# A change to a kernel

A Trainium2 kernel in Tile for eight cores. Each change is traced through the code before it is run; then its result is given, and at the end why.

## The inputs

From the reference program:

~~~python
kernel_name = 'mk_sandwich_d1_jaxref_r8_531cce'
~~~

The reference program's inputs, by name, type and shape, before any split over the cores:

~~~text
L0_attn_x: bfloat16 [4, 1024, 128]
L0_attn_wq: bfloat16 [128, 32]
L0_attn_bq: bfloat16 [32]
L0_attn_wqc: bfloat16 [32, 0]
L0_attn_bqc: bfloat16 [0]
L0_attn_wqr: bfloat16 [128, 128]
L0_attn_bqr: bfloat16 [128]
L0_attn_wkv: bfloat16 [128, 32]
L0_attn_bkv: bfloat16 [32]
L0_attn_wkr: bfloat16 [128, 128]
L0_attn_bkr: bfloat16 [128]
L0_attn_wkc: bfloat16 [32, 0]
L0_attn_bkc: bfloat16 [0]
L0_attn_wv: bfloat16 [32, 128]
L0_attn_bv: bfloat16 [128]
L0_attn_wo: bfloat16 [128, 128]
L0_attn_bo: bfloat16 [128]
L0_ffn_ln_scale: bfloat16 [128]
L0_ffn_ln_bias: bfloat16 [128]
L0_ffn_gate_w: bfloat16 [8, 128]
L0_ffn_Wg: bfloat16 [8, 128, 256]
L0_ffn_Wu: bfloat16 [8, 128, 256]
L0_ffn_Wd: bfloat16 [8, 256, 128]
L0_ffn_sWg: bfloat16 [128, 256]
L0_ffn_sWu: bfloat16 [128, 256]
L0_ffn_sWd: bfloat16 [256, 128]
~~~

## The kernel

This version passes the check below.

~~~python
import math
import numpy as np
import ml_dtypes
import concourse.bass as bass
import concourse.tile as tile
from concourse import mybir
F32 = mybir.dt.float32
BF16 = mybir.dt.bfloat16
ACT = mybir.ActivationFunctionType
ALU = mybir.AluOpType
NE = 8
SCALE = 1.0 / math.sqrt(8.0)
def input_shard_spec():
    return {"L0_attn_x": (("core_a", "core_b"), None, None)}
def _tables():
    inv = 1.0 / 10000.0 ** (np.arange(0, 128, 2, dtype=np.float32) / 128)
    ang = np.arange(1024, dtype=np.float32)[:, None] * inv[None, :]
    emb = np.concatenate([ang, ang], axis=-1)
    cos = np.cos(emb).T.astype(np.float32)
    sin = np.sin(emb).T.astype(np.float32)
    sin[:64] *= -1.0
    cs = np.stack([cos, sin], axis=1)
    own = cs.reshape(128, 2, 4, 2, 2, 64)
    csk = cs.reshape(128, 2, 4, 256)
    csm = np.stack([np.concatenate([csk, own[:, :, :, :, h, :].reshape(128, 2, 4, 128)], axis=3).transpose(0, 2, 1, 3)
                    for h in range(2)])
    i = np.arange(128)[:, None] % 64
    k = np.arange(128)[None, :]
    ml = np.stack([np.where((k - 64 * h >= 1) & (np.minimum(k - 64 * h - 1, 63) == i), -30000.0, 0.0) for h in range(2)])
    mr = (i >= np.arange(64)[None, :]).astype(np.float32)
    dm = np.concatenate([ml, np.stack([mr, mr])], axis=2)
    bf = ml_dtypes.bfloat16
    return csm.astype(bf), dm.astype(bf)
def kernel(tc, ins, outs):
    nc = tc.nc
    out = outs[0]
    g = {k: ins["L0_" + k] for k in (
        "attn_x", "attn_wqr", "attn_bqr", "attn_wkv", "attn_bkv", "attn_wkr", "attn_bkr",
        "attn_wv", "attn_bv", "attn_wo", "attn_bo", "ffn_ln_scale", "ffn_ln_bias",
        "ffn_gate_w", "ffn_Wg", "ffn_Wu", "ffn_Wd", "ffn_sWg", "ffn_sWu", "ffn_sWd")}
    x = g["attn_x"]
    csm_np, dm_np = _tables()
    csm_d = nc.inline_tensor(csm_np, name="csm_tab")
    dm_d = nc.inline_tensor(dm_np, name="dm_tab")
    idb_d = nc.inline_tensor(np.eye(128).astype(ml_dtypes.bfloat16), name="idb_tab")
    idf_d = nc.inline_tensor(np.eye(128).astype(np.float32), name="idf_tab")
    pm = np.zeros((128, 8), np.float32)
    for p in range(128):
        pm[p, (p // 8) % 8] = 1.0
    pm_d = nc.inline_tensor(np.repeat(pm[:, :, None], 128, axis=2).astype(ml_dtypes.bfloat16), name="pm_tab")
    half = nc.sync.partition_id() % 2
    half_pe = nc.tensor.partition_id() % 2
    from contextlib import ExitStack
    with ExitStack() as es:
        cst = es.enter_context(tc.sbuf_pool(name="cst", bufs=1))
        wrk = es.enter_context(tc.sbuf_pool(name="wrk", bufs=2))
        hpool = es.enter_context(tc.sbuf_pool(name="hp", bufs=4))
        ppool = es.enter_context(tc.sbuf_pool(name="pp", bufs=8))
        big = es.enter_context(tc.psum_pool(name="big", bufs=2))
        accp = es.enter_context(tc.psum_pool(name="accp", bufs=1))
        gup = es.enter_context(tc.psum_pool(name="gup", bufs=2))
        sml = es.enter_context(tc.psum_pool(name="sml", bufs=1))
        def T(shape, dt, name):
            return cst.tile(shape, dt, name=name)
        xk = T([128, 8, 128], BF16, "xk")
        xr = x[0].rearrange("(j p) e -> p j e", p=128)
        idb = T([128, 128], BF16, "idb")
        wk = T([128, 192], BF16, "wk")
        wq = T([128, 192], BF16, "wq")
        csm = T([128, 4, 2, 384], BF16, "csm")
        brow = T([128, 4, 192], BF16, "brow")
        oneb = T([128, 256], BF16, "oneb")
        rowb = T([10, 128], BF16, "rowb")
        wkv = T([128, 128], BF16, "wkv")
        wv = T([128, 128], BF16, "wv")
        xo = T([128, 4, 128], BF16, "xo")
        dm = T([128, 192], BF16, "dm")
        pmk = T([128, 8, 128], BF16, "pmk")
        idf = T([128, 128], F32, "idf")
        wob = T([128, 128], BF16, "wob")
        bo1 = T([1, 128], BF16, "bo1")
        vz = T([128, 8, 4, 160], BF16, "vz")
        epsc = T([128, 1], F32, "epsc")
        dum = T([128, 1], F32, "dum")
        EN = mybir.EngineType
        ends = {}
        def later(inst, eng):
            tc.add_manual_dep(inst.ins, ends[eng].ins.name, NOSYNC, reason="after the head")
            return inst
        NOSYNC = mybir.DependencyInfo(mybir.DependencyClass.NoSync, mybir.DependencyReason.DATA)
        with tc.manual_schedule(engines={EN.DVE, EN.PE, EN.Activation, EN.Pool}):
            nc.vector.memset(epsc[:], 1e-5)
            nc.vector.memset(oneb[:], 1.0)
            nc.gpsimd.memset(brow[:].bitcast(F32), 0.0)
            nc.gpsimd.memset(wkv[:], 0.0)
            nc.gpsimd.memset(wv[:], 0.0)
            dps = sml.tile([128, 512], F32, name="dps", tag="sml")
            nc.tensor.matmul(dps[:, 0:128], lhsT=oneb[:, 0:128], rhs=oneb[:].rearrange("p (a w) -> p a w", a=2)[:, bass.ds(half_pe, 1), :], start=True, stop=True)
            for n in range(22):
                nc.tensor.matmul(dps[:, 0:256], lhsT=oneb[:, 0:128], rhs=oneb[:], start=True, stop=True)
            for j in range(8):
                nc.vector.memset(vz[:, j].bitcast(F32), 0.0)
            mhalf = T([128, 8], F32, "mhalf")
            nc.gpsimd.memset(mhalf[:], -0.5)
            nc.sync.dma_start(out=xk[:, 0:2, :], in_=xr[:, 0:2, :])
            nc.scalar.activation(dum[:], epsc[:], ACT.Gelu)
            nc.sync.dma_start(out=xk[:, 2:4, :], in_=xr[:, 2:4, :])
            nc.sync.dma_start(out=wk[:, 0:128], in_=g["attn_wkr"][:, :])
            nc.gpsimd.dma_start(out=brow[0:1, 0, 0:128], in_=g["attn_bkr"][:].unsqueeze(0))
            nc.gpsimd.dma_start(out=brow[0:1, 1, 0:128], in_=g["attn_bqr"][:].unsqueeze(0))
            nc.sync.dma_start(out=wq[:, 0:128], in_=g["attn_wqr"][:, :])
            nc.scalar.dma_start(out=xk[:, 4:8, :], in_=xr[:, 4:8, :])
            nc.scalar.dma_start(out=idb[:], in_=idb_d[:, :])
            nc.gpsimd.dma_start(out=brow[0:1, 2, 0:32], in_=g["attn_bkv"][:].unsqueeze(0))
            nc.gpsimd.dma_start(out=brow[0:1, 3, 0:128], in_=g["attn_bv"][:].unsqueeze(0))
            nc.sync.dma_start(out=csm[:, 0], in_=csm_d[bass.ds(half, 1), :, 0].squeeze(0))
            nc.scalar.dma_start(out=wkv[:, 0:32], in_=g["attn_wkv"][:, :])
            nc.sync.dma_start(out=csm[:, 1], in_=csm_d[bass.ds(half, 1), :, 1].squeeze(0))
            nc.sync.dma_start(out=wv[0:32, :], in_=g["attn_wv"][:, :])
            nc.sync.dma_start(out=pmk[:], in_=pm_d[:, :, :])
            nc.sync.dma_start(out=csm[:, 2:4], in_=csm_d[bass.ds(half, 1), :, 2:4].squeeze(0))
            nc.sync.dma_start(out=dm[:], in_=dm_d[bass.ds(half, 1), :, :].squeeze(0))
            nc.sync.dma_start(out=wob[:], in_=g["attn_wo"][:, :])
            nc.sync.dma_start(out=bo1[:], in_=g["attn_bo"][:].unsqueeze(0))
            nc.sync.dma_start(out=rowb[0:8, :], in_=g["ffn_gate_w"][:, :])
            nc.sync.dma_start(out=rowb[8:9, :], in_=g["ffn_ln_scale"][:].unsqueeze(0))
            nc.sync.dma_start(out=rowb[9:10, :], in_=g["ffn_ln_bias"][:].unsqueeze(0))
            xov = x[0].rearrange("(c a h r) e -> h a r c e", a=2, h=2, r=64)
            for a in range(2):
                nc.sync.dma_start(out=xo[64 * a:64 * a + 64, :, :], in_=xov[bass.ds(half, 1), a].squeeze(0))
            nc.sync.dma_start(out=idf[:], in_=idf_d[:, :])
            WG = T([128, 9, 256], BF16, "WG")
            WU = T([128, 9, 256], BF16, "WU")
            WD = T([128, 9, 2, 128], BF16, "WD")
            nc.sync.dma_start(out=WG[:, 8, :], in_=g["ffn_sWg"][:, :])
            nc.sync.dma_start(out=WU[:, 8, :], in_=g["ffn_sWu"][:, :])
            nc.sync.dma_start(out=WD[:, 8], in_=g["ffn_sWd"][:, :].rearrange("(i p) d -> p i d", p=128))
            nc.sync.dma_start(out=WG[:, 0:8, :], in_=g["ffn_Wg"].rearrange("n e i -> e n i"))
            nc.sync.dma_start(out=WU[:, 0:8, :], in_=g["ffn_Wu"].rearrange("n e i -> e n i"))
            for i in range(2):
                nc.sync.dma_start(out=WD[:, 0:8, i, :], in_=g["ffn_Wd"][:, 128 * i:128 * i + 128, :].rearrange("n p d -> p n d"))
            st = T([128, 8, 6], F32, "st")
            mv = T([128, 8, 2], F32, "mv")
            rs = T([128, 8], F32, "rs")
            sd = T([128, 8], F32, "sd")
            xn = T([128, 8, 128], BF16, "xn")
            xnT = T([128, 8, 128], BF16, "xnT")
            xnv = xnT[:].rearrange("p j (h r) -> p j h r", h=2)
            kq = T([128, 4, 384], BF16, "kq")
            qz = T([128, 8, 512], BF16, "qz")
            ckv = T([128, 1024], BF16, "ckv")
            gelus = []
            slow = [False]
            kqm = T([128, 3, 384], BF16, "kqm")
            kqx = T([128, 3], F32, "kqx")
            hb = T([128, 16], BF16, "hb")
            gflag = T([1, 1], mybir.dt.int32, "gflag")
            def bound():
                later(nc.vector.tensor_tensor(kqm[:, 0:2], kq[:, 0:2, :], kq[:, 2:4, :], ALU.max), "DVE")
                nc.vector.tensor_tensor(kqm[:, 2], kqm[:, 0], kqm[:, 1], ALU.max)
                nc.vector.reduce_max(kqx[:], kqm[:, 2].rearrange("p (n w) -> p n w", w=128), axis=mybir.AxisListType.X)
                later(nc.gpsimd.memset(hb[:], 0.0), "Pool")
                for i in range(2):
                    later(nc.gpsimd.tensor_copy(hb[64 * i:64 * i + 64, 8 * i:8 * i + 8], pmk[64 * i:64 * i + 64, :, 0]), "Pool")
                nc.vector.tensor_scalar(kqx[:], kqx[:], 1.0e15, 0.25, ALU.min, ALU.max)
                nc.gpsimd.tensor_tensor(yb[0][:, 128:130], kqx[:, 0:2], kqx[:, 2:3].to_broadcast([128, 2]), ALU.mult)
            def verdict():
                bd = sml.tile([16, 16], F32, name="bd", tag="sml")
                nc.tensor.matmul(bd[:], lhsT=hb[:], rhs=ev[0][:, :, 128:130], start=True, stop=True)
                over = wrk.tile([16, 16], F32, name="over")
                cnt = wrk.tile([16, 1], F32, name="cnt")
                nc.vector.tensor_scalar(over[:], bd[:], 60.0 * math.sqrt(8.0), None, ALU.is_gt)
                nc.vector.reduce_sum(cnt[:], over[:], axis=mybir.AxisListType.X)
                tot = sml.tile([1, 1], F32, name="tot", tag="sml")
                nc.tensor.matmul(tot[:], lhsT=cnt[:], rhs=ones[0:16, 0:1], start=True, stop=True)
                nc.vector.tensor_copy(gflag[:], tot[:])
            def st_stats(s):
                for j in (2 * s, 2 * s + 1):
                    nc.vector.bn_stats(st[:, j, :], xk[:, j, :])
                for j in (2 * s, 2 * s + 1):
                    nc.vector.bn_aggr(mv[:, j, :], st[:, j, :])
                sl = slice(2 * s, 2 * s + 2)
                nc.vector.tensor_scalar(sd[:, sl], mv[:, sl, 1], 1e-5, None, ALU.add)
                ends["Pool"] = nc.gpsimd.tensor_tensor(rs[:, sl], sd[:, sl], mhalf[:, 0:2], ALU.pow)
            tps = {}
            def st_norm(s):
                sl = slice(2 * s, 2 * s + 2)
                tp = tps[s] = gup.tile([128, 2, 128], BF16, name="tp", tag="gu")
                for i in range(2):
                    j = 2 * s + i
                    nc.vector.tensor_scalar(xn[:, j, :], xk[:, j, :], mv[:, j, 0:1], rs[:, j:j + 1], ALU.subtract, ALU.mult)
                    nc.tensor.transpose(tp[:, i, :], xn[:, j, :], idb[:])
            Ms, vvs, ts = {}, {}, {}
            def st_xnT(s):
                nc.scalar.copy(xnT[:, 2 * s:2 * s + 2, :], tps[s][:])
            def st_mm(s):
                M = Ms[s] = big.tile([128, 2, 512], F32, name="M", tag="big")
                for i in (1, 0):
                    for (w_, n, c0, wd, rhs) in ((wk, 0, 0, 256, xnT[:, 2 * s:2 * s + 2, :]),
                                                 (wq, 1, 256, 128, xnv[:, 2 * s:2 * s + 2, bass.ds(half_pe, 1), :])):
                        o = M[:, i, c0:c0 + wd]
                        nc.tensor.matmul(o, lhsT=w_[:, 64 * i:64 * i + 128], rhs=rhs, start=True, stop=False)
                        nc.tensor.matmul(o, lhsT=brow[:, n, 64 * i:64 * i + 128], rhs=oneb[:, 0:wd], start=False, stop=True)
                for i in range(2):
                    nc.tensor.matmul(M[:, i, 384:512], lhsT=wkv[:], rhs=xnT[:, 2 * s + i, :], start=True, stop=False)
                    nc.tensor.matmul(M[:, i, 384:512], lhsT=brow[:, 2, 0:128], rhs=oneb[:, 0:128], start=False, stop=True)
            def st_bt(s):
                bt = wrk.tile([128, 384], BF16, name="bt")
                t1 = wrk.tile([128, 384], BF16, name="t1")
                t2 = wrk.tile([128, 384], BF16, name="t2")
                ts[s] = t1, t2
                nc.scalar.copy(bt[:], Ms[s][:, 1, 0:384])
                nc.gpsimd.tensor_tensor(t2[:], bt[:], csm[:, s, 1, :], ALU.mult)
            def st_t1(s):
                nc.vector.tensor_tensor(ts[s][0][:], Ms[s][:, 0, 0:384], csm[:, s, 0, :], ALU.mult)
            def st_add(s):
                nc.vector.tensor_add(ts[s][0][:], ts[s][0][:], ts[s][1][:])
            def st_kq(s):
                gelus.append(nc.scalar.activation(kq[:, s, :], ts[s][0][:], ACT.Gelu))
            def st_ckv(s):
                gelus.append(nc.scalar.activation(ckv[:, 256 * s:256 * s + 256].rearrange("p (i k) -> p i k", i=2), Ms[s][:, :, 384:512], ACT.Gelu))
            def st_qz(s):
                nc.vector.tensor_tensor(qz[:, :, 128 * s:128 * s + 128], kq[:, s, 256:384].unsqueeze(1).to_broadcast([128, 8, 128]), pmk[:], ALU.mult)
            def st_v(s):
                if s % 2 == 0:
                    pool_, tag_ = ((accp, "acc"), (sml, "sml"))[s // 2]
                    vvs[s] = pool_.tile([128, 2, 2, 128], F32, name="vv", tag=tag_)
                    vvs[s + 1] = vvs[s]
                for i in range(2):
                    j = 2 * s + i
                    ends["PE"] = nc.tensor.matmul(vvs[s][:, s % 2, i, :], lhsT=ckv[:, 128 * j:128 * j + 128], rhs=wv[:], start=True, stop=True)
            def st_vz(s):
                for i in range(2):
                    j = 2 * s + i
                    ends["DVE"] = nc.vector.tensor_copy(vz[:, j].rearrange("p r (m w) -> p r m w", w=40)[:, :, :, 0:8],
                                          vvs[s][:, s % 2, i, :].rearrange("p (r m d) -> p r m d", r=4, m=4))
            def fill(n):
                for _ in range(n):
                    nc.tensor.matmul(dps[:, 0:256], lhsT=oneb[:, 0:128], rhs=oneb[:], start=True, stop=True)
            st_stats(0)
            nc.gpsimd.tensor_copy(wk[:, 128:192], wk[:, 0:64])
            nc.gpsimd.tensor_copy(brow[0:1, 0:2, 128:192], brow[0:1, 0:2, 0:64])
            st_stats(1)
            nc.gpsimd.tensor_copy(wq[:, 128:192], wq[:, 0:64])
            st_stats(2)
            st_norm(0)
            st_xnT(0)
            fill(2)
            st_stats(3)
            st_norm(1)
            st_xnT(1)
            st_mm(0)
            st_norm(2)
            st_bt(0)
            st_xnT(2)
            st_mm(1)
            st_norm(3)
            st_t1(0)
            st_bt(1)
            st_xnT(3)
            st_ckv(0)
            st_add(0)
            st_t1(1)
            st_kq(0)
            st_mm(2)
            st_v(0)
            st_bt(2)
            st_add(1)
            st_qz(0)
            st_ckv(1)
            st_kq(1)
            st_t1(2)
            st_mm(3)
            st_v(1)
            st_bt(3)
            st_add(2)
            st_qz(1)
            st_ckv(2)
            st_kq(2)
            st_t1(3)
            st_vz(0)
            st_add(3)
            st_ckv(3)
            st_kq(3)
            st_qz(2)
            st_v(2)
            st_v(3)
            st_vz(1)
            st_qz(3)
            st_vz(2)
            st_vz(3)
        em = T([128, 4, 32], BF16, "em")
        ones = T([128, 128], F32, "ones")
        ebase = T([128, 8], F32, "ebase")
        mr8 = T([128, 4, 8], F32, "mr8")
        later(nc.gpsimd.memset(em[:], 0.0), "Pool")
        for m in range(4):
            later(nc.gpsimd.memset(em[:, m, 8 * m:8 * m + 8], 1.0), "Pool")
        later(nc.gpsimd.memset(ones[:], 1.0), "Pool")
        later(nc.gpsimd.memset(ebase[:], math.e), "Pool")
        later(nc.gpsimd.memset(mr8[:], 3.0e38), "Pool")
        wst = T([128, 6], F32, "wst")
        wmv = T([128, 2], F32, "wmv")
        wo32 = T([128, 128], F32, "wo32")
        bo32 = T([1, 128], F32, "bo32")
        colb = T([128, 10], F32, "colb")
        gws = T([128, 8], F32, "gws")
        gwl = T([128, 8], F32, "gwl")
        gcb = T([128, 8], F32, "gcb")
        bst = T([1, 6], F32, "bst")
        bob = T([128, 128], F32, "bob")
        bmv = T([1, 2], F32, "bmv")
        bvc = T([128, 1], F32, "bvc")
        def consts():
            later(nc.vector.bn_stats(wst[:], wob[:]), "DVE")
            nc.vector.bn_aggr(wmv[:], wst[:])
            nc.vector.tensor_scalar(wo32[:], wob[:], wmv[:, 0:1], None, ALU.subtract)
            later(nc.vector.bn_stats(bst[:], bo1[:]), "DVE")
            nc.vector.bn_aggr(bmv[:], bst[:])
            nc.vector.tensor_scalar(bo32[:], bo1[:], bmv[:, 0:1], None, ALU.subtract)
            cb_ps = sml.tile([128, 10], BF16, name="cb_ps", tag="sml")
            later(nc.tensor.transpose(cb_ps[:], rowb[:], idb[0:10, 0:10]), "PE")
            nc.vector.tensor_copy(colb[:], cb_ps[:])
            bc_ps = sml.tile([128, 1], F32, name="bc_ps", tag="sml")
            later(nc.tensor.matmul(bc_ps[:], lhsT=brow[:, 3, 0:128], rhs=oneb[:, 0:1], start=True, stop=True), "PE")
            nc.vector.tensor_copy(bvc[:], bc_ps[:])
            bw_ps = sml.tile([1, 128], F32, name="bw_ps", tag="sml")
            nc.tensor.matmul(bw_ps[:], lhsT=bvc[:], rhs=wo32[:], start=True, stop=True)
            nc.vector.tensor_add(bo32[:], bo32[:], bw_ps[:])
            bb_ps = sml.tile([128, 128], F32, name="bb_ps", tag="sml")
            nc.tensor.matmul(bb_ps[:], lhsT=ones[0:1, :], rhs=bo32[:], start=True, stop=True)
            nc.vector.tensor_copy(bob[:], bb_ps[:])
            nc.vector.tensor_scalar(gws[:], colb[:, 0:8], colb[:, 8:9], None, ALU.mult)
            nc.vector.tensor_scalar(gwl[:], colb[:, 0:8], colb[:, 9:10], None, ALU.mult)
            gc_ps = sml.tile([128, 8], F32, name="gc_ps", tag="sml")
            nc.tensor.matmul(gc_ps[:], lhsT=ones[:], rhs=gwl[:], start=True, stop=True)
            nc.vector.tensor_copy(gcb[:], gc_ps[:])
        yb = [T([128, 130 if c == 0 else 128], BF16, f"yb{c}") for c in range(4)]
        ev = [T([128, 8, 130 if c == 0 else 128], BF16, f"ev{c}") for c in range(4)]
        ysl = T([128, 4, 128], BF16, "ysl")
        evs = T([128, 8, 512], BF16, "evs")
        ccs = ExitStack()
        es.callback(ccs.close)
        cc = ccs.enter_context(tc.collective(replica_groups=[list(range(8))], shared_outs=[e_[:] for e_ in ev], sems=4))
        ov = out.rearrange("b (c a h r) e -> c a h r b e", a=2, h=2, r=64)
        def share(c):
            inc = cc.remote_dma_broadcast_einops(ev[c][:], yb[c][:], remote_sem=cc.sems[c], repeat="R p f -> S p R f")
            cc.wait_inc(cc.sems[c], inc, acquire=[ev[c][:]])
            if c < 3:
                stores(c, ev[c][:, :, 0:128])
        def stores(c, src):
            for a in range(2):
                for h in range(2):
                    eng = nc.scalar if c == 3 and a == 1 else nc.sync
                    eng.dma_start(out=ov[c, a, h], in_=src[64 * a:64 * a + 64].rearrange("r (b h) e -> r h b e", h=2)[:, h])
        def groups_of(c):
            per_m = [[(m, j, 2 * c if j <= 2 * c else 2 * c + 1, 128 if j <= 2 * c else 64) for j in range(2 * c + 2)] for m in range(4)]
            if c == 0:
                gs = [per_m[0] + per_m[1], per_m[2] + per_m[3]]
            elif c == 1:
                gs = per_m
            elif c == 2:
                gs = []
                for h in range(2):
                    gs += [per_m[2 * h][0:4], per_m[2 * h + 1][0:4], per_m[2 * h][4:6] + per_m[2 * h + 1][4:6]]
            else:
                gs = []
                for m in range(4):
                    gs += [per_m[m][0:4], per_m[m][4:8]]
            res = []
            for gr in gs:
                o, lst = 0, []
                for (m, j, q0, w) in gr:
                    lst.append((m, j, q0, w, o))
                    o += w
                res.append((lst, o))
            return res
        def emit_scores(c, lst, W):
            Ps = []
            for rp in range(2):
                S = big.tile([128, 2, 512], F32, name="S", tag="big")
                P = ppool.tile([128, 2, 512], BF16, name="P")
                for (m, j, q0, w, off) in lst:
                    for i in range(2):
                        pe(nc.tensor.matmul(S[:, i, off:off + w],
                                            lhsT=kq[64 * i:64 * i + 64, j // 2, 128 * (j % 2):128 * (j % 2) + 128],
                                            rhs=qz[64 * i:64 * i + 64, 4 * rp + m, 64 * q0:64 * q0 + w], start=True, stop=(j < 2 * c),
                                            skip_group_check=True))
                    if j >= 2 * c:
                        for i in range(2):
                            pe(nc.tensor.matmul(S[:, i, off:off + 64], lhsT=dm[64 * i:64 * i + 64, 0:128], rhs=dm[64 * i:64 * i + 64, 128:192],
                                                start=False, stop=True, skip_group_check=True))
                exps.append(nc.scalar.activation(P[:, :, 0:W], S[:, :, 0:W], ACT.Exp, scale=SCALE))
                ei = exps[-1]
                if c == 0:
                    for gi_ in gelus:
                        tc.add_manual_dep(ei.ins, gi_.ins.name, mybir.DependencyInfo(mybir.DependencyClass.NoSync, mybir.DependencyReason.DATA),
                                          reason="table order")
                Ps.append(P)
                yield Ps
        accs, started = {}, {}
        last_pe = [None]
        exps = []
        pe_order = [True]
        def pe(inst):
            if pe_order[0]:
                if last_pe[0] is not None:
                    tc.add_manual_dep(inst.ins, last_pe[0].ins.name, NOSYNC, reason="PE order")
                last_pe[0] = inst
            return inst
        def emit_av(c, lst, Ps, last):
            if c not in accs:
                accs[c] = accp.tile([128, 2, 128], F32, name="acc", tag="acc")
                started[c] = [False] * 4
            acc = accs[c]
            for idx, (m, j, q0, w, off) in enumerate(lst):
                c0 = 64 * (q0 - 2 * c)
                for t in range(2):
                    for r in range(4):
                        lw = vz[:, j, r, 32 * m:32 * m + 32] if t == 0 else em[:, m, :]
                        pe(nc.tensor.matmul(acc[32 * r:32 * r + 32, t, c0:128], lhsT=lw, rhs=Ps[r % 2][:, r // 2, off:off + w],
                                            start=not started[c][r], stop=(last and idx == len(lst) - 1 and t == 1),
                                            skip_group_check=True))
                        started[c][r] = True
        def ln_stats(src, name):
            s6 = wrk.tile([128, 6], F32, name=name + "s6")
            m2 = wrk.tile([128, 2], F32, name=name + "m2")
            v = wrk.tile([128, 1], F32, name=name + "v")
            r_ = wrk.tile([128, 1], F32, name=name + "r")
            nc.vector.bn_stats(s6[:], src)
            nc.vector.bn_aggr(m2[:], s6[:])
            nc.vector.tensor_scalar(v[:], m2[:, 1:2], 1e-5, None, ALU.add)
            nc.gpsimd.tensor_tensor(r_[:], v[:], mhalf[:, 0:1], ALU.pow)
            return m2, r_
        fs = {}
        work = []
        finals = []
        def front(c, src, f):
            m2, r_ = ln_stats(src, "a")
            yield
            x1 = f["x1"] = wrk.tile([128, 128], F32, name="x1")
            nc.vector.scalar_tensor_tensor(x1[:], in0=src, scalar=r_[:], in1=xo[:, c, :], op0=ALU.mult, op1=ALU.add)
            m1, r1 = ln_stats(x1[:], "b")
            yield
            xf = f["xf"] = wrk.tile([128, 128], F32, name="xf")
            (nc.gpsimd if c < 3 else nc.vector).tensor_scalar(xf[:], x1[:], m1[:, 0:1], r1[:], ALU.subtract, ALU.mult)
            rv = wrk.tile([128, 1], F32, name="rv")
            r2 = f["r2"] = wrk.tile([128, 1], F32, name="r2")
            nc.gpsimd.tensor_tensor(rv[:], r1[:], r1[:], ALU.mult)
            nc.gpsimd.tensor_tensor(rv[:], rv[:], m1[:, 1:2], ALU.mult)
            nc.gpsimd.tensor_scalar(rv[:], rv[:], 1.0, 1e-5, ALU.mult, ALU.add)
            nc.gpsimd.tensor_tensor(r2[:], rv[:], mhalf[:, 0:1], ALU.pow)
            yield
        def project(oT):
            a_ps = sml.tile([128, 128], F32, name="a_ps", tag="sml")
            pe(nc.tensor.matmul(a_ps[:], lhsT=oT[:], rhs=wo32[:], start=True, stop=True))
            a_sb = wrk.tile([128, 128], F32, name="a_sb")
            nc.vector.tensor_add(a_sb[:], a_ps[:], bob[:])
            return a_sb
        def logits(c, f):
            lg = f["lg"] = wrk.tile([128, 8], F32, name="lg")
            t8 = f["t8"] = wrk.tile([128, 8], F32, name="t8")
            lg_ps = f["lg_ps"]
            nc.vector.scalar_tensor_tensor(lg[:], in0=lg_ps[:], scalar=f["r2"][:], in1=gcb[:], op0=ALU.mult, op1=ALU.add)
            nc.vector.max(t8[:], lg[:])
        def select(c, f):
            nsel = f["nsel"] = wrk.tile([128, 8], F32, name="nsel")
            nc.vector.tensor_copy(mr8[:, c, 0:2], f["t8"][:, 0:2])
            nc.vector.match_replace(out=nsel[:], in_to_replace=mr8[:, c, :], in_values=f["lg"][:], imm_value=3.0e38)
        def weights(f, ex, z):
            w = f["w"] = wrk.tile([128, 8], F32, name="w")
            s2 = wrk.tile([128, 1], F32, name="s2")
            nc.vector.scalar_tensor_tensor(w[:], in0=f["nsel"][:], scalar=3.0e38, in1=ex[:], op0=ALU.is_equal, op1=ALU.mult)
            nc.vector.reduce_sum(s2[:], w[:], axis=mybir.AxisListType.X)
            nc.vector.scalar_tensor_tensor(s2[:], in0=z[:], scalar=1e-5, in1=s2[:], op0=ALU.mult, op1=ALU.add)
            nc.vector.reciprocal(s2[:], s2[:])
            nc.vector.tensor_scalar(w[:], w[:], s2[:], None, ALU.mult)
        def guarded():
            slow[0] = True
            del work[:], tq[:], hq[:], finals[:]
            neg = T([128, 256], F32, "neg")
            msk = T([128, 2, 128], mybir.dt.uint32, "msk")
            mps = gup.tile([128, 512], F32, name="mps", tag="gu")
            nc.vector.memset(neg[:], -1.0e37)
            nc.vector.memset(msk[0:64, 1, :], 1)
            nc.vector.memset(msk[64:128, 0, :], 0)
            for a in range(2):
                nc.tensor.matmul(mps[64 * a:64 * a + 64, 0:128], lhsT=dm[64 * a:64 * a + 64, 128:192], rhs=dm[64 * a:64 * a + 64, 0:128], start=True, stop=True)
                nc.vector.tensor_scalar(msk[64 * a:64 * a + 64, a, :], mps[64 * a:64 * a + 64, 0:128], -1.0, None, ALU.is_lt)
            for c in range(4):
                nk = 2 * c + 2
                op = sml.tile([128, 2, 128], F32, name="oa_s", tag="sml")
                for m in range(4):
                    for r in range(4):
                        i, m8 = r // 2, 4 * (r % 2) + m
                        S = big.tile([128, 1024], F32, name="S_s", tag="big")
                        for s in range(c + 1):
                            nc.tensor.matmul(S[:, 256 * s:256 * s + 256], lhsT=qz[64 * i:64 * i + 64, m8, 128 * c:128 * c + 128],
                                             rhs=kq[64 * i:64 * i + 64, s, 0:256], start=True, stop=True)
                        nc.vector.copy_predicated(S[:, 256 * c:256 * c + 256], msk[:].rearrange("p a k -> p (a k)"), neg[:])
                        mx = wrk.tile([128, 1], F32, name="mx_s")
                        nc.vector.reduce_max(mx[:], S[:, 0:128 * nk], axis=mybir.AxisListType.X)
                        nc.vector.tensor_scalar(mx[:], mx[:], -SCALE, None, ALU.mult)
                        Pq = wrk.tile([128, 1024], BF16, name="P_s")
                        nc.scalar.activation(Pq[:, 0:128 * nk], S[:, 0:128 * nk], ACT.Exp, scale=SCALE, bias=mx[:])
                        pt = gup.tile([128, 8, 128], BF16, name="pt_s", tag="gu")
                        for j in range(nk):
                            nc.tensor.transpose(pt[:, j, :], Pq[:, 128 * j:128 * j + 128], idb[:])
                        Pk = wrk.tile([128, 8, 128], BF16, name="Pk_s")
                        nc.scalar.copy(Pk[:, 0:nk], pt[:, 0:nk])
                        for t in range(2):
                            for j in range(nk):
                                lw = vz[:, j, r, 32 * m:32 * m + 32] if t == 0 else em[:, m, :]
                                nc.tensor.matmul(op[32 * r:32 * r + 32, t, :], lhsT=lw, rhs=Pk[:, j, :], start=(m == 0 and t == 0 and j == 0),
                                                 stop=(m == 3 and t == 1 and j == nk - 1), skip_group_check=True)
                oa = wrk.tile([128, 2, 128], F32, name="oa")
                nc.vector.tensor_copy(oa[:], op[:])
                for _ in chain(c, oa):
                    pass
                while work or tq or hq:
                    unit_experts()
                while finals:
                    step(finals)
            with tc.collective(replica_groups=[list(range(8))], shared_outs=[evs[:]], sems=1) as c2:
                inc = c2.remote_dma_broadcast_einops(evs[:], ysl[:].rearrange("p c e -> p (c e)"), remote_sem=c2.sems[0], repeat="R p f -> S p R f")
                c2.wait_inc(c2.sems[0], inc, acquire=[evs[:]])
            for c in range(3):
                stores(c, evs[:, :, 128 * c:128 * c + 128])
            nc.vector.tensor_copy(ev[3][:], evs[:, :, 384:512])
        def chain(c, oa):
            f = fs[c] = {}
            rden = wrk.tile([128, 128], F32, name="rden")
            oT = wrk.tile([128, 128], F32, name="oT")
            nc.vector.reciprocal(rden[:, 0:64], oa[:, 1, 0:64])
            yield
            yield
            nc.vector.reciprocal(rden[:, 64:128], oa[:, 1, 64:128])
            nc.gpsimd.tensor_mul(oT[:], oa[:, 0, :], rden[:])
            yield
            yield
            yield
            yield
            yield
            a_sb = project(oT)
            fr = front(c, a_sb[:], f)
            next(fr)
            yield
            yield
            next(fr)
            yield
            yield
            next(fr)
            yield
            yield
            yield
            yield
            yield
            yield
            xfp = sml.tile([128, 128], F32, name="xfp", tag="sml")
            pe(nc.tensor.transpose(xfp[:], f["xf"][:], idf[:]))
            xfT = wrk.tile([128, 128], F32, name="xfT")
            xfb = f["xfb"] = wrk.tile([128, 128], BF16, name="xfb")
            nc.vector.tensor_copy(xfT[:], xfp[:])
            nc.vector.tensor_copy(xfb[:], xfT[:])
            yield
            work.extend((c, e) for e in (8, 0, 1, 2, 3, 4, 5, 6, 7))
            f["fo"] = [wrk.tile([128, 128], F32, name=f"fo{n}") for n in range(2)]
            f["used"] = [False, False]
            yield
            lg_ps = f["lg_ps"] = sml.tile([128, 8], F32, name="lg_ps", tag="sml")
            pe(nc.tensor.matmul(lg_ps[:], lhsT=xfT[:], rhs=gws[:], start=True, stop=True))
            logits(c, f)
            nmx = wrk.tile([128, 1], F32, name="nmx")
            nc.vector.tensor_scalar(nmx[:], f["t8"][:, 0:1], -1.0, None, ALU.mult)
            select(c, f)
            yield
            ex = wrk.tile([128, 8], F32, name="ex")
            z = wrk.tile([128, 1], F32, name="z")
            nc.scalar.activation(ex[:], f["lg"][:], ACT.Exp, bias=nmx[:], accum_out=z[:])
            yield
            yield
            yield
            weights(f, ex, z)
            yield
        def add_y(f, n, e, y):
            fo, used = f["fo"][n], f["used"]
            if e == 8:
                nc.vector.tensor_copy(fo[:], y)
            elif not used[n]:
                nc.vector.tensor_scalar(fo[:], y, f["w"][:, e:e + 1], None, ALU.mult)
            else:
                nc.vector.scalar_tensor_tensor(fo[:], in0=y, scalar=f["w"][:, e:e + 1], in1=fo[:], op0=ALU.mult, op1=ALU.add)
            used[n] = True
        def down(y, h_, e_):
            for i in range(2):
                pe(nc.tensor.matmul(y, lhsT=h_[:, 128 * i:128 * i + 128], rhs=WD[:, e_, i, :], start=(i == 0), stop=(i == 1)))
        def gate_up(o, c, e):
            for k_, W_ in ((0, WG), (1, WU)):
                for i in range(2):
                    pe(nc.tensor.matmul(o[:, 256 * k_ + 128 * i:256 * k_ + 128 * i + 128], lhsT=W_[:, e, 128 * i:128 * i + 128], rhs=fs[c]["xfb"][:],
                                        start=True, stop=True))
        def final(c):
            f = fs[c]
            fo = f["fo"][0]
            if f["used"][1]:
                nc.vector.tensor_add(fo[:], fo[:], f["fo"][1][:])
            m3, r3 = ln_stats(fo[:], "c")
            yield
            eng = nc.gpsimd if c < 3 else nc.vector
            eng.tensor_scalar(fo[:], fo[:], m3[:, 0:1], r3[:], ALU.subtract, ALU.mult)
            eng.tensor_add(ysl[:, c] if slow[0] else yb[c][:, 0:128], fo[:], f["x1"][:])
            if not slow[0]:
                share(c)
            yield
        tq, hq = [], []
        def unit_experts():
            new, y = None, None
            if work:
                c, e = work.pop(0)
                gu = gup.tile([128, 512], F32, name="gu", tag="gu")
                gate_up(gu, c, e)
                th = hpool.tile([128, 256], BF16, name="th")
                nc.scalar.activation(th[:], gu[:, 0:256], ACT.Tanh, scale=0.5)
                new = (c, e, gu, th)
            if hq:
                c2, e2, h2 = hq.pop(0)
                y = sml.tile([128, 128], F32, name="y1", tag="sml")
                down(y[:], h2, e2)
            if tq:
                product()
            if y is not None:
                add_y(fs[c2], 0, e2, y[:])
                if e2 == 7:
                    finals.append(final(c2))
            if new:
                tq.append(new)
        def product():
            c1, e1, gu1, th1 = tq.pop(0)
            h1 = hpool.tile([128, 256], BF16, name="h1")
            nc.vector.scalar_tensor_tensor(h1[:], in0=th1[:], scalar=1.0, in1=gu1[:, 0:256], op0=ALU.add, op1=ALU.mult)
            nc.vector.scalar_tensor_tensor(h1[:], in0=h1[:], scalar=0.5, in1=gu1[:, 256:512], op0=ALU.mult, op1=ALU.mult)
            hq.append((c1, e1, h1))
        def step(q):
            while q:
                try:
                    return next(q[0]) or 0
                except StopIteration:
                    q.pop(0)
            return 0
        sets = [(c, lst, W, gi == len(groups_of(c)) - 1) for c in range(4) for gi, (lst, W) in enumerate(groups_of(c))]
        consts()
        bound()
        avq = []
        cq = []
        def flush_av(u):
            if avq and (u is None or avq[0][0] <= u):
                _, c, lst, Ps, last = avq.pop(0)
                emit_av(c, lst, Ps, last)
                if last and c < 3:
                    oa = wrk.tile([128, 2, 128], F32, name="oa")
                    nc.vector.tensor_copy(oa[:], accs[c][:])
                    cq.append(chain(c, oa))
        EN = mybir.EngineType
        u = 0
        for (c, lst, W, lastg) in sets:
            for rp, Ps in enumerate(emit_scores(c, lst, W)):
                flush_av(u)
                step(cq)
                step(cq)
                unit_experts()
                step(finals)
                u += 1
            h = (len(lst) + 1) // 2
            avq.append((u + 1, c, lst[:h], Ps, False))
            avq.append((u + 2, c, lst[h:], Ps, lastg))
        while avq:
            flush_av(None)
        while cq:
            step(cq)
        pe_order[0] = False
        with tc.manual_schedule(engines={EN.DVE, EN.PE, EN.Activation, EN.Pool}):
            def tail_experts(c, items, slots):
                f = fs[c]
                pairs = [items[i:i + 2] for i in range(0, len(items), 2)]
                ys = []
                slots = list(slots)
                def new_y():
                    slots.append(slots.pop(0))
                    pool_, tag_ = slots[-1]
                    return pool_.tile([128, 2, 128], F32, name="y", tag=tag_)
                def load(pair):
                    gu = big.tile([128, 2, 512], F32, name="gu2", tag="big")
                    for _ in range(dummies[0]):
                        nc.tensor.matmul(gu[:, 0, :], lhsT=qz[:, 0, 0:128], rhs=qz[:, 1, :], start=True, stop=True)
                    for n, e in enumerate(pair):
                        gate_up(gu[:, n], c, e)
                    th = hpool.tile([128, 2, 256], BF16, name="th2")
                    nc.scalar.activation(th[:, 0:len(pair)], gu[:, 0:len(pair), 0:256], ACT.Silu)
                    return pair, gu, th
                def sums():
                    for n, e, y in ys.pop(0):
                        add_y(f, n, e, y)
                nxt = load(pairs.pop(0)) if pairs else None
                yield
                mine = [h for h in hq if h[0] == c]
                if mine:
                    y = new_y()
                    for n, (_, e_, h_) in enumerate(mine):
                        down(y[:, n, :], h_, e_)
                    ys.append([(n, e_, y[:, n, :]) for n, (_, e_, h_) in enumerate(mine)])
                while nxt:
                    pair, gu, th = nxt
                    n2 = len(pair)
                    nxt = load(pairs.pop(0)) if pairs else None
                    h1 = hpool.tile([128, 2, 256], BF16, name="h2")
                    nc.vector.tensor_mul(h1[:, 0:n2], th[:, 0:n2], gu[:, 0:n2, 256:512])
                    y = new_y()
                    for n, e in enumerate(pair):
                        down(y[:, n, :], h1[:, n], e)
                    yield
                    while len(ys) == 1 and "w" not in f:
                        yield True
                    if ys:
                        sums()
                        yield
                    ys.append([(n, e, y[:, n, :]) for n, e in enumerate(pair)])
                while "w" not in f:
                    yield True
                while ys:
                    sums()
                yield from final(c)
            def tail_chain(c, warm):
                f = fs[c] = {}
                rden = wrk.tile([128, 128], F32, name="rden")
                oT = wrk.tile([128, 128], F32, name="oT")
                oa = accs[c]
                nc.vector.reciprocal(rden[:, 0:64], oa[:, 1, 0:64])
                nc.vector.reciprocal(rden[:, 64:128], oa[:, 1, 64:128])
                nc.vector.tensor_mul(oT[:], oa[:, 0, :], rden[:])
                warm(3)
                a_sb = project(oT)
                d = accp.tile([128, 512], F32, name="dps", tag="acc")
                def busy(n):
                    for _ in range(n):
                        nc.tensor.matmul(d[:], lhsT=qz[:, 0, 0:128], rhs=qz[:, 1, :], start=True, stop=True)
                busy(2)
                for n, _ in enumerate(front(c, a_sb[:], f)):
                    if n == 0:
                        verdict()
                    yield 1
                    busy(2)
                xfp = sml.tile([128, 128], F32, name="xfp", tag="sml")
                nc.tensor.transpose(xfp[:], f["xf"][:], idf[:])
                yield 1
                xfT = wrk.tile([128, 128], F32, name="xfT")
                xfb = f["xfb"] = wrk.tile([128, 128], BF16, name="xfb")
                nc.vector.tensor_copy(xfT[:], xfp[:])
                nc.scalar.copy(xfb[:], xfp[:])
                f["fo"] = [wrk.tile([128, 128], F32, name=f"fo{n}") for n in range(2)]
                f["used"] = [False, False]
                lg_ps = f["lg_ps"] = sml.tile([128, 8], F32, name="lg_ps", tag="sml")
                nc.tensor.matmul(lg_ps[:], lhsT=xfT[:], rhs=gws[:], start=True, stop=True)
                last = tail_experts(c, [8, 0, 1, 2, 3, 4, 5, 6, 7], [(accp, "acc"), (sml, "sml")])
                next(last)
                yield 1
                eq.insert(0, last)
                logits(c, f)
                ex = wrk.tile([128, 8], F32, name="ex")
                z = wrk.tile([128, 1], F32, name="z")
                nc.vector.tensor_scalar(ex[:], f["lg"][:], f["t8"][:, 0:1], None, ALU.subtract)
                nc.gpsimd.tensor_tensor(ex[:], ebase[:], ex[:], ALU.pow)
                select(c, f)
                yield 3
                nc.vector.reduce_sum(z[:], ex[:], axis=mybir.AxisListType.X)
                weights(f, ex, z)
                yield 0
            def warm(n):
                d = gup.tile([128, 512], F32, name="dps", tag="gu")
                for _ in range(n):
                    nc.tensor.matmul(d[:, 0:512], lhsT=qz[:, 0, 0:128], rhs=qz[:, 1, :], start=True, stop=True)
            left = [e for (c_, e) in work]
            while tq:
                product()
            dummies = [0]
            eq = finals + [tail_experts(2, left, [(gup, "gu"), (gup, "gu")])]
            def piece():
                for gen in list(eq):
                    try:
                        if not next(gen):
                            return gen
                    except StopIteration:
                        eq.remove(gen)
                return None
            next(eq[-1])
            for n in tail_chain(3, warm):
                for _ in range(n):
                    piece()
            dummies[0] = 0
            while eq:
                gen = piece()
                if len(eq) > 1 and gen is eq[0]:
                    eq.append(eq.pop(0))
        ccs.close()
        fl = nc.values_load(gflag[0:1, 0:1], min_val=0, max_val=256, skip_runtime_bounds_check_because="a count of 256 comparisons")
        with tc.If(fl > 0, preferred_fallthrough_block=False):
            guarded()
        stores(3, ev[3][:])
~~~

## The check

Each version is built for the chip and then run in the instruction-level simulator with its race detector on. The run must end, and the outputs must be finite and agree with the reference within bounds. A version can fail by a data race, a semaphore race, a deadlock, NaN or inf, wrong values, a read of memory that it has not written, or a refusal by the build. The simulator fills memory that was never written with NaN and refuses most reads of bytes that still belong to an earlier tile. Tile gives a tile its slot at its first write; tiles of one tag take their slots in the order in which the code first writes them, while other ready work may be reordered; a deadlock over slots is found when the kernel is built.

## Change 1, to the kernel above

~~~diff
--- before.py
+++ after.py
@@ -235,8 +235,9 @@
                     ends["DVE"] = nc.vector.tensor_copy(vz[:, j].rearrange("p r (m w) -> p r m w", w=40)[:, :, :, 0:8],
                                           vvs[s][:, s % 2, i, :].rearrange("p (r m d) -> p r m d", r=4, m=4))
             def fill(n):
+                d = gup.tile([128, 512], F32, name="dps", tag="gu")
                 for _ in range(n):
-                    nc.tensor.matmul(dps[:, 0:256], lhsT=oneb[:, 0:128], rhs=oneb[:], start=True, stop=True)
+                    nc.tensor.matmul(d[:, 0:256], lhsT=oneb[:, 0:128], rhs=oneb[:], start=True, stop=True)
             st_stats(0)
             nc.gpsimd.tensor_copy(wk[:, 128:192], wk[:, 0:64])
             nc.gpsimd.tensor_copy(brow[0:1, 0:2, 128:192], brow[0:1, 0:2, 0:64])
@@ -254,6 +255,7 @@
             st_bt(0)
             st_xnT(2)
             st_mm(1)
+            fill(5)
             st_norm(3)
             st_t1(0)
             st_bt(1)
@@ -263,6 +265,7 @@
             st_t1(1)
             st_kq(0)
             st_mm(2)
+            fill(5)
             st_v(0)
             st_bt(2)
             st_add(1)
@@ -271,6 +274,7 @@
             st_kq(1)
             st_t1(2)
             st_mm(3)
+            fill(5)
             st_v(1)
             st_bt(3)
             st_add(2)
@@ -285,6 +289,7 @@
             st_qz(2)
             st_v(2)
             st_v(3)
+            fill(5)
             st_vz(1)
             st_qz(3)
             st_vz(2)
@@ -662,8 +667,14 @@
                     cq.append(chain(c, oa))
         EN = mybir.EngineType
         u = 0
+        warmups = {1: 7, 2: 0, 3: 0}
         for (c, lst, W, lastg) in sets:
             for rp, Ps in enumerate(emit_scores(c, lst, W)):
+                if u in warmups:
+                    if u == 1:
+                        wps = sml.tile([128, 512], F32, name="wps", tag="sml")
+                    for _ in range(warmups[u]):
+                        pe(nc.tensor.matmul(wps[:], lhsT=qz[:, 0, 0:128], rhs=qz[:, 1, :], start=True, stop=True))
                 flush_av(u)
                 step(cq)
                 step(cq)
~~~

### Trace

1. The hunks in order.
 - Hunk 1: `fill` takes a new tile `d` [128, 512] F32 from `gup`, tag "gu" (2 slots). Its matmuls write `d[:, 0:256]`, no longer the `sml` tile `dps`.
 - Hunks 2 to 5: `fill(5)` is added after `st_mm(1)`, `st_mm(2)`, `st_mm(3)` and `st_v(3)`, each taking one more "gu" tile.
 - Hunk 6: `warmups = {1: 7, 2: 0, 3: 0}`. At u = 1 a tile `wps` [128, 512] F32 of tag "sml" (1 slot) gets seven matmuls from `qz`, chained through `pe`.

2. PSUM space. `big` is 2 slots of 2×512×4 = 4096 bytes, so 4 banks. `accp` is 1, `gup` 2 and `sml` 1, eight in all. `d` is 512×4 = 2048 bytes, one bank, and so is `wps`. Neither enlarges its slot: `gu` and the first `dps` already have those sizes. The total stays at eight banks.

3. Operands of `fill`. The stationary operand `oneb[:, 0:128]` and the moving `oneb[:]` (256 columns) are bf16 in SBUF. Both are filled by `nc.vector.memset(oneb[:], 1.0)` ahead of the first PE work. Output is 256 F32 columns, 1024 bytes, inside one bank. Columns 256 to 511 of `d` stay unwritten, and no line reads `d` at all. No NaN can leave it.

4. Can the "gu" slots lock up inside the manual schedule, where PE order is the code's order? The first writes of the tag run tp0, d0, tp1, tp2, d1, tp3, d2, d3, d4. tp0 takes slot A and d0 slot B. tp1 needs a slot: A returns after `st_xnT(0)`, an ACT copy written before the fill, and B after d0's own matmuls. tp2 takes whichever remains; at worst it waits for `st_xnT(1)`, already written before `st_norm(2)`.

5. Middle trip: d1 after `st_mm(1)`. The holders are tp1 and tp2, whose readers are `st_xnT(1)` and `st_xnT(2)`. On ACT, `st_bt(0)` stands between them, reading `Ms[0][:, 1, 0:384]`, which `st_mm(0)` wrote earlier on PE. So ACT reaches `st_xnT(2)` without anything from d1 or later. `st_mm(1)` itself already needs xnT of 2 and 3, that is `st_xnT(1)`. tp3 then needs tp2's release or d1's end, both behind it. No cycle forms.

6. d2 after `st_mm(2)`: the holders are tp3 and d1. tp3's reader `st_xnT(3)` follows `st_bt(1)` on ACT; `st_bt(1)` needs only `st_mm(1)`, and its `wrk` tiles have two slots. `st_mm(2)` waits for M0's readers `st_bt(0)`, `st_t1(0)` and `st_ckv(0)`, all written above it. d3 and d4 find slots used by PE alone or by the finished tp3. The last trip, d4 after `st_v(3)`, also waits on earlier instructions only.

7. Is there a bank conflict? Every access to a `d` is a TensorE write. The neighbours in the same banks are transposes (TensorE) and `st_xnT` copies (ScalarE). A slot passes on only after its accessors release it, so ScalarE's read of tp and a later fill write are separated by that wait. Between two PE writes, the Trainium skill's PSUM page says matmuls start and complete in program order; these all use the full array, so its row-tile exception does not arise.

8. Does a fill damage an accumulation through `start=True`? The PSUM page says the first-matmul flag clears bits over the whole bank for the written quadrants. `fill` touches banks of `gup` only. The groups nearby (M in `big`, vv in `accp` and `sml`) are in other banks. The transposes in tp accumulate nothing, and every later `gu` group begins with a `start=True` matmul. Thus no partial sum is lost.

9. The old `dps` in `sml`: it ends with the 22 initial matmuls now, so `vvs[2]` takes the slot after fewer PE writes. The closure no longer names `dps` from outside, so no stale access to that slot remains.

10. `ends["PE"]` is still set by `st_v(3)`, and the last `fill(5)` comes after it. `later` adds only NoSync edges; data waits of `cb_ps` and `bc_ps` come from their own operands and the "sml" slot. Their ordering against d4 has no correctness content, because the banks differ.

11. `wps` at u = 1: set 0 is (c = 0, group 0), so u = 0 and 1 are its two rp trips. `consts()` and `bound()` ran before; `avq` and `cq` are empty. In the code's "sml" order `wps` follows `gc_ps` and precedes chain(0)'s `a_ps`. `gc_ps` is released after `nc.vector.tensor_copy(gcb[:], gc_ps[:])`.

12. Could the `pe` chain lock? Score matmuls of u = 2 wait behind `wps`, which waits for `gc_ps`. The consts chain (`cb_ps`, `bc_ps`, `bw_ps`, `bb_ps`, `gc_ps`) depends on DMAs, Pool memsets, DVE work and the release of vv in `sml` by `st_vz(3)`; none comes from scores. Its PE instructions are outside the `pe` chain, so they are free to go first. After the seventh matmul `wps` has no reader and frees the slot for `a_ps`.

13. Operands of `wps`: `qz[:, 0, 0:128]` and `qz[:, 1, :]`, bf16, 128×128 and 128×512. All four `st_qz` together write all 512 columns of every head, so the read is covered, and the dependence on `st_qz(3)` holds it. Output is 512 columns, exactly one bank. At u = 2 and u = 3 the loop count is 0; `wps` is already bound and not touched.

14. Weighing: every new write lands in a tile that nobody reads, operands are initialised, and slot waits point backwards. The riskiest new access is `wps` in the single-slot "sml" tag within the PE chain; the `gcb` copy, independent of any score, closes it. Next is d1 among the tp tiles, closed by `st_xnT(1)` and `st_xnT(2)` preceding it. The forecast is a pass.

Verdict before the run: it passes the check (chance of passing: 94 in 100).

### Result

The version passed the check.

## Why change 1 passed

A near version deadlocked:

~~~text
concourse.bass_interp.DeadlockException: Deadlock detected!
Tile vv_397 (needed by I-398, InstMatmult from kernel.py::231) is waiting for a slot of tag 'sml' of pool 'sml' (bufs=1); all of that tag's slots are held by dps_148.
If the tiles on a line above must be live at the same time, raise bufs= for their tag or give some of them another tag.
Core 0, ins I-399, InstMatmult from kernel.py::231 deadlocked waiting for instruction I-398, InstMatmult from kernel.py::231 to start in instruction I-399
Core 0, ins I-400, InstMatmult from kernel.py::231 deadlocked waiting for instruction I-398, InstMatmult from kernel.py::231 to start in instruction I-400
[cut]
~~~

From that version to this one:

~~~diff
--- before.py
+++ after.py
@@ -236,6 +236,7 @@
                                           vvs[s][:, s % 2, i, :].rearrange("p (r m d) -> p r m d", r=4, m=4))
             def fill(n):
+                d = gup.tile([128, 512], F32, name="dps", tag="gu")
                 for _ in range(n):
-                    nc.tensor.matmul(dps[:, 0:256], lhsT=oneb[:, 0:128], rhs=oneb[:], start=True, stop=True)
+                    nc.tensor.matmul(d[:, 0:256], lhsT=oneb[:, 0:128], rhs=oneb[:], start=True, stop=True)
             st_stats(0)
             nc.gpsimd.tensor_copy(wk[:, 128:192], wk[:, 0:64])
~~~

The place most likely to break is the single "sml" slot. It is first held by the head's `dps`. It must then pass to the `vv` tile that `st_v(2)` takes through `((accp, "acc"), (sml, "sml"))[s // 2]`. A slot returns only after all accessors of its tile.

In the near version `fill` still wrote `dps[:, 0:256]`. With a `fill` call standing after `st_v(3)`, `dps` had an accessor behind the `vv` matmuls in the fixed PE order of `tc.manual_schedule`. `vv` waited for `dps` to release; the last `dps` matmuls waited on PE behind `vv`. The message says this: `Tile vv_397` waits for a slot of tag 'sml', "all of that tag's slots are held by dps_148". The fill after `st_v(3)` closes the ring: by the code it is the only writer of that `dps` placed behind `st_v(2)`, though the printed part does not name its matmuls.

Here `d = gup.tile([128, 512], F32, name="dps", tag="gu")` gives each fill its own tile, so the `sml` `dps` ends with its 22 head matmuls. The five `d` tiles share the two "gu" slots with the four `tp` tiles, and each slot's earlier readers, the `st_xnT` copies, depend on nothing behind the waiting fill. The rule is Tile's slot release, shown by the message.

The trace in hindsight. The forecast was right. Step 9 decided it: `dps` ends before `vvs[2]` takes "sml". It gave this as a remark on stale access and did not say that a later `dps` write would close a ring. Steps 4 to 6 close the "gu" order, and step 12 the `wps` slot.

Step 9 is false in "after fewer PE writes" only if taken over the added fills; against the passing kernel it holds: 22 matmuls against 24, since `fill(2)` wrote `dps` too; the single matmul into `dps[:, 0:128]` is in both.

The pass settles the doubts over the `gu` and `wps` slots at build, and the simulator reported no race; behaviour on a chip is not run.

To carry over. When filler matmuls are added to a manually ordered PE stream, check that the tile they write is not the holder of a one-slot tag whose next tile is first written earlier in that stream.
